# Embedding gather, three interaction layers and a three-layer output tower

A Trainium2 kernel in raw Bass, and a series of changes to it. Each change is traced through the code, then its result is given.

Eight pairs of batch chunks go through three interaction layers, two pairs per trip of a loop that each engine runs for itself. The gpsimd queue gathers embedding rows. The scalar engine pads them into `emb_pad`, and the tensor engine turns them into PSUM, where they are split into three bf16 parts kept in `xp`. Matmuls with the 0/1 columns of `sel_sb` add the three parts in `xp` and replicate the sums into the three slots of `bc` in the order of `FILLS`, while other replicas come back by DMA through `x_dram`; vector and gpsimd products are then accumulated in `acc`. Summed layer outputs feed a tower of three matmul layers, and every cross-engine step is ordered by hand-written semaphore counts.

## The inputs

The reference program's inputs, by name, type and shape:

~~~text
dense_ctx: float32 [512, 16]
ids: int32 [512, 32]
tbl_0: float32 [1250, 16]
tbl_1: float32 [125000, 16]
tbl_2: float32 [125000, 16]
tbl_3: float32 [1000, 16]
tbl_4: float32 [1000, 16]
tbl_5: float32 [12500, 16]
tbl_6: float32 [12500, 16]
tbl_7: float32 [1250, 16]
tbl_8: float32 [12500, 16]
tbl_9: float32 [12500, 16]
tbl_10: float32 [12500, 16]
tbl_11: float32 [12500, 16]
tbl_12: float32 [12500, 16]
tbl_13: float32 [125000, 16]
tbl_14: float32 [12500, 16]
tbl_15: float32 [1250, 16]
tbl_16: float32 [125000, 16]
tbl_17: float32 [12500, 16]
tbl_18: float32 [1250, 16]
tbl_19: float32 [1250, 16]
tbl_20: float32 [1000, 16]
tbl_21: float32 [125000, 16]
tbl_22: float32 [125000, 16]
tbl_23: float32 [12500, 16]
tbl_24: float32 [1000, 16]
tbl_25: float32 [1250, 16]
tbl_26: float32 [1000, 16]
tbl_27: float32 [12500, 16]
tbl_28: float32 [1250, 16]
tbl_29: float32 [1000, 16]
tbl_30: float32 [1250, 16]
tbl_31: float32 [12500, 16]
W_top1: float32 [208, 512]
b_top1: float32 [512]
W_top2: float32 [512, 256]
b_top2: float32 [256]
W_top3: float32 [256, 1]
L0_rec_W0: float32 [32, 32, 64]
L0_rec_W1: float32 [32, 64, 64]
L0_rec_W2: float32 [32, 64, 64]
~~~

## The kernel

This version passes the check below.

~~~python
from contextlib import ExitStack
import numpy as np
import concourse.bass as bass
from concourse import mybir
F32 = mybir.dt.float32
BF16 = mybir.dt.bfloat16
I32 = mybir.dt.int32
ALU = mybir.AluOpType
ACT = mybir.ActivationFunctionType
AX_X = mybir.AxisListType.X
B, M, D, H = 512, 32, 16, 64
P = 128
CH = 512
PAIR = 2 * CH
S = PAIR // D
DC = D // 2
NP = B // S
NR = NP // 2
FH = M // 2
OUT1, OUT2, NCTX = 512, 256, 16
T1 = 5
FLAT = T1 - 1
T2 = M * H // P
PARTS = 3
DMA_TILES = (3, 4, 5, 6, 7, 8, 9, 10, 11, 12, 13, 14, 15)
KEPT_TILES = tuple(t for t in range(T2) if t not in DMA_TILES)
ORDER2 = (3, 4, 6, 0, 5, 7, 9, 1, 8, 10, 12, 2, 11, 13, 14, 15)
ORDER3 = DMA_TILES + KEPT_TILES
POOL_TILES = {("L2", 0): (5, 8, 11), ("L3", 0): (5, 8, 11, 14, 0),
              ("L2", 1): (5, 8, 11), ("L3", 1): (5, 8, 11, 14, 0)}
DVE_SLOTS = 6
POOL_SLOTS = 4
BC_SLOTS = 3
GATHERS_FIRST = 11
PAD_AT, TURN_AT, HI_AT, REST_AT, MID_AT, LO_AT, KEEP_AT = 1, 3, 4, 7, 8, 9, 9
WARM_UPS = (16, 9, 12)
WARM_FROM = 7
AHEAD = (12, 13, 14)
TOWER2_AT, TOWER3_AT = (4, 7), 11
ADD_AT = 8
SUM3_AT = 4
def fill_order():
    order = []
    for j in range(2):
        order += [("bc", j, t) for t in ORDER2 if t in KEPT_TILES]
        order += [("rep", j + 1, 0)] + [("shift", j + 1, t) for t in range(FLAT)]
    return order + [("none", 2, 0)] * (-len(order) % BC_SLOTS)
FILLS = fill_order()
REAL_FILLS = [x for x in FILLS if x[0] != "none"]
FIRST_FILLS = 1 + FLAT
COPIES = [x for x in FILLS if x[0] in ("bc", "rep")]
PRODUCTS = [(layer, j, t) for j in range(2) for layer, order in (("L2", ORDER2), ("L3", ORDER3)) for t in order]
DVE_PRODUCTS = [x for x in PRODUCTS if x[2] not in POOL_TILES[x[:2]]]
POOL_PRODUCTS = [x for x in PRODUCTS if x[2] in POOL_TILES[x[:2]]]
assert len(AHEAD) == BC_SLOTS
assert len(DVE_PRODUCTS) % DVE_SLOTS == 0 and len(POOL_PRODUCTS) % POOL_SLOTS == 0
assert all(("L2", j, ORDER2[-1]) in DVE_PRODUCTS and ("L3", j, ORDER3[-1]) in DVE_PRODUCTS for j in range(2))
assert all(x in DVE_PRODUCTS for x in PRODUCTS if x[0] == "L2" and x[2] in KEPT_TILES)
def interaction_tower(nc, ids, starts, table, sel, ident, w0a, w0b, w1, w2, ctx_t,
                      wt1, bt1, wt2, bt2, wt3, x_dram, out):
    with ExitStack() as ctx:
        def sb(name, shape, dt=F32):
            return ctx.enter_context(nc.sbuf_tensor(name, shape, dt))
        def sem(name):
            return ctx.enter_context(nc.semaphore(name))
        idx = sb("idx", [P, FH], I32)
        starts_sb = sb("starts_sb", [P, FH], I32)
        rows = sb("rows", [P, FH], I32)
        emb = sb("emb", [P, 2, FH, D])
        emb_pad = sb("emb_pad", [P, DC, 2 * M])
        unread = sb("unread", [P, 2])
        sel_sb = sb("sel_sb", [PARTS * M, sel.shape[1]], BF16)
        id_sb = sb("id_sb", [P, S])
        x_hi = sb("x_hi", [2 * M, CH], BF16)
        x_mid = sb("x_mid", [2 * M, CH], BF16)
        x_lo = sb("x_lo", [2 * M, CH], BF16)
        x_rest = sb("x_rest", [2 * M, CH])
        xp = sb("xp", [PARTS * M, 2, PAIR], BF16)
        x_rep = sb("x_rep", [P, PAIR])
        first_rest = sb("first_rest", [2 * M, PAIR])
        x_all = sb("x_all", [2 * M, CH])
        x_swap = sb("x_swap", [2 * M, CH])
        x_bc = sb("x_bc", [P, T2, PAIR])
        xk1 = sb("xk1", [P, PAIR])
        xk2 = sb("xk2", [P, PAIR])
        z1 = sb("z1", [P, T1, PAIR])
        z = sb("z", [P, DVE_SLOTS, PAIR])
        zp = sb("zp", [P, POOL_SLOTS, PAIR])
        relu = sb("relu", [P, 2, CH])
        sums = sb("sums", [P, 3, B])
        w0_sb = sb("w0_sb", [P, T1, H])
        w0b_sb = sb("w0b_sb", [P, FLAT, H])
        w1_sb = sb("w1_sb", [P, T2, H])
        w2_sb = sb("w2_sb", [P, T2, H])
        wt1a_sb = sb("wt1a_sb", [P, OUT1])
        wt1b_sb = sb("wt1b_sb", [H + NCTX, OUT1])
        wt1c_sb = sb("wt1c_sb", [P, OUT1])
        wt2_sb = sb("wt2_sb", [P, OUT1 // P, OUT2])
        wt3_sb = sb("wt3_sb", [P, OUT2 // P])
        bt1_sb = sb("bt1_sb", [P, OUT1 // P])
        bt2_sb = sb("bt2_sb", [P, OUT2 // P])
        h_a = sb("h_a", [P, B])
        h_b = sb("h_b", [H + NCTX, B])
        h1 = z1[:, 0:2, :].rearrange("p a (c b) -> p (a c) b", b=B)
        h2 = z1[:, 2, :].rearrange("p (c b) -> p c b", b=B)
        upper = z1[0:H, 3:5, :].rearrange("p a (c b) -> p (a c) b", b=B)[:, 0:3, :]
        y_sb = z1[0:1, 4, B:2 * B]
        assert PARTS == 3 and PAIR == 2 * CH
        acc = ctx.enter_context(nc.psum_tensor("acc", [P, 2, CH], F32))
        bc = ctx.enter_context(nc.psum_tensor("bc", [P, BC_SLOTS, PAIR], F32))
        s_idx = sem("idx_loaded")
        s_zero = sem("padding_zeroed")
        s_rows = sem("rows_numbered")
        s_padded = sem("rows_padded")
        s_go = sem("gathers_may_start")
        s_nearly = sem("all_but_last_of_first_rows_gathered")
        s_gathered = sem("rows_gathered")
        s_const = sem("x_constants_loaded")
        s_w = sem("layer_weights_loaded")
        s_wt = sem("tower_weights_loaded")
        s_w0 = sem("w0_folded")
        s_first_turned = sem("first_pair_turned")
        s_first_hi = sem("first_pair_hi_split")
        s_first_rest = sem("first_pair_rest_left")
        s_first_mid = sem("first_pair_mid_split")
        s_first_lo = sem("first_pair_lo_split")
        s_turned = sem("rows_turned")
        s_hi = sem("hi_split")
        s_rest = sem("rest_left")
        s_mid = sem("mid_split")
        s_lo = sem("lo_split")
        s_xp = [sem(f"parts_in_place_{j}") for j in range(2)]
        s_fill = sem("psum_filled")
        s_copy = sem("replica_copied")
        s_all = sem("x_all_ready")
        s_swap = sem("x_swapped")
        s_dram = sem("x_in_dram")
        s_xd = {t: sem(f"replica_{t}_loaded") for t in DMA_TILES}
        s_z1 = sem("layer1_products")
        s_z = sem("products_by_vector")
        s_zp = sem("products_by_gpsimd")
        s_used = sem("vector_products_used")
        s_zp_used = sem("gpsimd_products_used")
        s_layer1 = sem("layer1_accumulated")
        s_xk = {n: sem(f"xk{n}_ready") for n in (1, 2)}
        s_relu = {n: sem(f"relu{n}_ready") for n in (1, 2, 3)}
        s_sum = sem("dims_summed")
        s_upper = sem("upper_moved")
        s_h = sem("tower_input_ready")
        s_m1 = sem("tower1_accumulated")
        s_h1 = sem("tower1_ready")
        s_m2 = sem("tower2_accumulated")
        s_h2 = sem("tower2_ready")
        s_m3 = sem("tower3_accumulated")
        s_y = sem("y_ready")
        s_out = sem("out_written")
        block = ctx.enter_context(nc.Block())
        def filled(r, kind, j, t=0):
            return FIRST_FILLS + r * len(REAL_FILLS) + REAL_FILLS.index((kind, j, t)) + 1
        def gathered(p):
            return 16 * (WARM_FROM + FH * p)
        def relu3_read(r, j):
            return pair(r, j) + 1
        def stored(p):
            return 16 * 2 * (p + 1)
        def swapped(p):
            return 16 * 4 * (p + 1)
        def copied(r, kind, j, t=0):
            return 1 + r * len(COPIES) + COPIES.index((kind, j, t)) + 1
        def product(r, layer, j, t):
            return r * len(DVE_PRODUCTS) + DVE_PRODUCTS.index((layer, j, t)) + 1
        def pool_product(r, layer, j, t):
            return r * len(POOL_PRODUCTS) + POOL_PRODUCTS.index((layer, j, t)) + 1
        def product1(r, j, t):
            return T1 * (2 * r + j) + t + 1
        def parts(r):
            return 16 * 2 * PARTS * (r + 1)
        def used(r, layer, j, t):
            return DVE_SLOTS + product(r, layer, j, t)
        def pair(r, j):
            return 2 * r + j + 1
        tower_parts = (slice(0, B - S), slice(B - S, B))
        first_three = bc[0:PARTS * M, FILLS.index(("shift", 2, 1)) % BC_SLOTS, :]
        def chunk(c):
            return slice(c * CH, (c + 1) * CH)
        def tower1_psum(n):
            return bc[:, n // 2, (n % 2) * B:(n % 2 + 1) * B]
        def fill_slot(kind, j, t=0):
            return FILLS.index((kind, j, t)) % BC_SLOTS
        def product_slot(layer, j, t):
            return DVE_PRODUCTS.index((layer, j, t)) % DVE_SLOTS
        def pool_slot(layer, j, t):
            return POOL_PRODUCTS.index((layer, j, t)) % POOL_SLOTS
        def wait_replica(eng, r, layer, j, t):
            if t in DMA_TILES:
                eng.wait_ge(s_xd[t], 16 * 2 * pair(r, j))
            else:
                eng.wait_ge(s_copy, copied(r, "bc", j, t))
        @block.sync
        def _(sp):
            def load_indices(p):
                for g in range(2):
                    sp.dma_start(idx[g * S:(g + 1) * S, :],
                                 ids.rearrange("(p s) (g f) -> p g s f", s=S, g=2)[p, g]).then_inc(s_idx, 16)
            def place_part(n, j):
                for c in range(2):
                    sp.dma_start(xp[n * M:(n + 1) * M, j, chunk(c)],
                                 (x_hi, x_mid, x_lo)[n][c * M:(c + 1) * M, :]).then_inc(s_xp[j], 16)
            load_indices(0)
            sp.dma_start(starts_sb[:], starts).then_inc(s_idx, 16)
            sp.dma_start(sel_sb[:], sel).then_inc(s_const, 16)
            for g in range(2):
                sp.dma_start(id_sb[g * S:(g + 1) * S, :], ident).then_inc(s_const, 16)
            sp.dma_start(w0_sb[:], w0a).then_inc(s_w, 16)
            sp.dma_start(w0b_sb[:], w0b).then_inc(s_w, 16)
            sp.dma_start(w1_sb[:], w1.rearrange("m h k -> (m h) k").rearrange("(t p) k -> p t k", p=P)
                         ).then_inc(s_w, 16)
            sp.dma_start(w2_sb[:], w2.rearrange("m h k -> (m h) k").rearrange("(t p) k -> p t k", p=P)
                         ).then_inc(s_w, 16)
            sp.dma_start(wt1a_sb[:], wt1[0:P, :]).then_inc(s_wt, 16)
            sp.dma_start(wt1b_sb[:], wt1[P:P + H + NCTX, :]).then_inc(s_wt, 16)
            for q in range(2):
                sp.dma_start(wt1c_sb[q * H:(q + 1) * H, :], wt1[P:P + H, :]).then_inc(s_wt, 16)
            sp.dma_start(wt2_sb[:], wt2.rearrange("(t p) n -> p t n", p=P)).then_inc(s_wt, 16)
            sp.dma_start(wt3_sb[:], wt3).then_inc(s_wt, 16)
            sp.dma_start(bt1_sb[:], bt1).then_inc(s_wt, 16)
            sp.dma_start(bt2_sb[:], bt2).then_inc(s_wt, 16)
            sp.dma_start(h_b[H:H + NCTX, :], ctx_t).then_inc(s_wt, 16)
            def store_x(p):
                sp.wait_ge(s_all, p + 1)
                for c in range(2):
                    sp.dma_start(x_dram[p, :, chunk(c)], x_all[c * M:(c + 1) * M, :]).then_inc(s_dram, 16)
            def swap_halves():
                for q in range(0, 2 * M, M):
                    for to, of in ((q, q + M // 2), (q + M // 2, q)):
                        sp.dma_start(x_swap[to:to + M // 2, :], x_all[of:of + M // 2, :]).then_inc(s_swap, 16)
            def load_replicas(p, t):
                for q in range(2):
                    row = x_dram[p, 2 * t + q:2 * t + q + 1, :]
                    sp.dma_start(x_bc[q * H:(q + 1) * H, t, :], row.to_broadcast([H, PAIR])
                                 ).then_inc(s_xd[t], 16)
            sp.wait_ge(s_rows, 1)
            load_indices(1)
            store_x(0)
            swap_halves()
            sp.wait_ge(s_dram, stored(0))
            for t in DMA_TILES:
                load_replicas(0, t)
            def pass_(r, j, load, more):
                p = 2 * r + j
                if load:
                    sp.wait_ge(s_rows, p + 2)
                    load_indices(p + 2)
                if not more:
                    return
                for n, s_part in enumerate((s_hi, s_mid, s_lo)):
                    sp.wait_ge(s_part, p + 1)
                    place_part(n, 1 - j)
                store_x(p + 1)
                sp.wait_ge(s_dram, stored(p + 1))
                swap_halves()
                for t in DMA_TILES:
                    if ("L3", j, t) in DVE_PRODUCTS:
                        sp.wait_ge(s_z, product(r, "L3", j, t))
                    else:
                        sp.wait_ge(s_zp, pool_product(r, "L3", j, t))
                    load_replicas(p + 1, t)
            with sp.Fori(0, NR - 1) as r:
                for j in range(2):
                    pass_(r, j, True, True)
            pass_(NR - 1, 0, False, True)
            sp.wait_ge(s_y, 2)
            sp.dma_start(out.rearrange("b n -> n b"), y_sb).then_inc(s_out, 16)
            sp.wait_ge(s_out, 16)
        @block.gpsimd
        def _(pool):
            def number_rows(p):
                pool.wait_ge(s_idx, 16 * (2 * p + 3))
                nc.gpsimd.tensor_tensor(rows[:], idx[:], starts_sb[:], ALU.add).then_inc(s_rows, 1)
            def gather(j, first, last, s_done=s_gathered):
                for f in range(first, last):
                    nc.gpsimd.indirect_dma_start(
                        emb[:, j, f, :], None, table,
                        bass.IndirectOffsetOnAxis(rows[:, f:f + 1], axis=0)).then_inc(s_done, 16)
            def multiply(r, layer, j):
                xk, s_ready = (xk1, s_xk[1]) if layer == "L2" else (xk2, s_xk[2])
                pool.wait_ge(s_ready, 4 * pair(r, j))
                for which, _, t in [x for x in POOL_PRODUCTS if x[:2] == (layer, j)]:
                    wait_replica(pool, r, layer, j, t)
                    pool.wait_ge(s_zp_used, pool_product(r, layer, j, t))
                    nc.gpsimd.tensor_tensor(zp[:, pool_slot(layer, j, t), :], x_bc[:, t, :], xk[:],
                                            ALU.mult).then_inc(s_zp, 1)
            def pass_(r, j, more):
                multiply(r, "L2", j)
                if more:
                    p = 2 * r + j + 2
                    pool.wait_ge(s_gathered, gathered(p - 1))
                    number_rows(p)
                    pool.wait_ge(s_padded, 2 * (p - 1))
                    pool.wait_ge(s_rows, p + 1)
                    nc.gpsimd.sem_inc(s_go, 1)
                    gather(j, 0, GATHERS_FIRST)
                multiply(r, "L3", j)
                if more:
                    gather(j, GATHERS_FIRST, FH)
            number_rows(0)
            pool.wait_ge(s_rows, 1)
            gather(0, 0, FH - WARM_FROM, s_nearly)
            gather(0, FH - WARM_FROM, FH)
            pool.wait_ge(s_gathered, gathered(0))
            pool.wait_ge(s_nearly, 16 * (FH - WARM_FROM))
            number_rows(1)
            pool.wait_ge(s_rows, 2)
            gather(1, 0, FH)
            with pool.Fori(0, NR - 1) as r:
                for j in range(2):
                    pass_(r, j, True)
            for j in range(2):
                pass_(NR - 1, j, False)
        @block.scalar
        def _(act):
            def copy_bc(r, j, t):
                act.wait_ge(s_z, product(r, "L2", j, t))
                nc.scalar.activation(x_bc[:, t, :], bc[:, fill_slot("bc", j, t), :], ACT.Copy).then_inc(s_copy, 1)
            def copy_rep(r, j):
                act.wait_ge(s_fill, filled(r, "rep", j))
                nc.scalar.activation(x_rep[:], bc[:, fill_slot("rep", j), :], ACT.Copy).then_inc(s_copy, 1)
            def pad(j):
                padded = emb_pad[:].rearrange("p d (c g f) -> p g d c f", c=2, g=2)
                for g in range(2):
                    nc.scalar.activation(padded[g * S:(g + 1) * S, g, :, :, :],
                                         emb[g * S:(g + 1) * S, j, :, :].rearrange("p f (c d) -> p d c f", c=2),
                                         ACT.Copy).then_inc(s_padded, 1)
            def split_hi(n, at):
                act.wait_ge(s_turned, n)
                nc.scalar.activation(x_hi[:], acc[0:2 * M, at, :], ACT.Copy).then_inc(s_hi, 1)
            def keep_x(at):
                nc.scalar.activation(x_all[:], acc[0:2 * M, at, :], ACT.Copy).then_inc(s_all, 1)
            def split_mid(n):
                act.wait_ge(s_rest, n)
                nc.scalar.activation(x_mid[:], x_rest[:], ACT.Copy).then_inc(s_mid, 1)
            def evacuate(layer, at):
                if layer < 3:
                    xk = (xk1, xk2)[layer - 1]
                    for c in range(2):
                        for half in range(2):
                            nc.scalar.activation(xk[half * H:(half + 1) * H, c * CH:(c + 1) * CH],
                                                 acc[c * H:(c + 1) * H, at, :], ACT.Relu).then_inc(s_xk[layer], 1)
                nc.scalar.activation(relu[:, at, :], acc[:, at, :], ACT.Relu).then_inc(s_relu[layer], 1)
            def move_upper(part):
                act.wait_ge(s_sum, 3 * NP - 2 + part)
                cols, layers = tower_parts[part], slice(0, 3 - part)
                nc.scalar.activation(upper[:, layers, cols], sums[H:P, layers, cols], ACT.Copy).then_inc(s_upper, 1)
            def tower1(part):
                cols = tower_parts[part]
                for n in range(OUT1 // P):
                    act.wait_ge(s_m1, (OUT1 // P) * part + n + 1)
                    nc.scalar.activation(h1[:, n, cols], tower1_psum(n)[:, cols], ACT.Relu,
                                         bias=bt1_sb[:, n:n + 1]).then_inc(s_h1, 1)
            def tower2_and_3(part):
                cols = tower_parts[part]
                for n in range(OUT2 // P):
                    act.wait_ge(s_m2, (OUT2 // P) * part + n + 1)
                    nc.scalar.activation(h2[:, n, cols], bc[:, 2, n * B:(n + 1) * B][:, cols], ACT.Relu,
                                         bias=bt2_sb[:, n:n + 1]).then_inc(s_h2, 1)
                act.wait_ge(s_m3, part + 1)
                nc.scalar.activation(y_sb[:, cols], acc[0:1, 0, cols], ACT.Copy).then_inc(s_y, 1)
            def pass_(r, j, more, last=False):
                for n, t in enumerate(ORDER2):
                    if t in KEPT_TILES:
                        copy_bc(r, j, t)
                    if last and n == 7:
                        move_upper(0)
                    if more and n == PAD_AT:
                        act.wait_ge(s_gathered, gathered(2 * r + j + 1))
                        pad(1 - j)
                    if more and n == HI_AT:
                        split_hi(pair(r, j), 1 - j)
                    if more and n == MID_AT:
                        split_mid(pair(r, j))
                    if more and n == KEEP_AT:
                        act.wait_ge(s_rest, pair(r, j))
                        act.wait_ge(s_dram, stored(2 * r + j))
                        act.wait_ge(s_swap, swapped(2 * r + j))
                        keep_x(1 - j)
                if more:
                    copy_rep(r, j + 1)
                act.wait_ge(s_used, used(r, "L2", j, ORDER2[-1]))
                evacuate(2, j)
                if more:
                    act.wait_ge(s_layer1, 2 * pair(r, j + 1))
                    evacuate(1, 1 - j)
                if last:
                    act.wait_ge(s_wt, 16 * 9)
                    tower1(0)
                    move_upper(1)
                    tower2_and_3(0)
                act.wait_ge(s_used, used(r, "L3", j, ORDER3[-1]))
                evacuate(3, j)
            nc.scalar.sem_inc(s_relu[3], 1)
            act.wait_ge(s_zero, 1)
            nc.scalar.activation(unread[:, 1:2], unread[:, 0:1], ACT.Copy)
            act.wait_ge(s_nearly, 16 * (FH - WARM_FROM))
            act.wait_ge(s_gathered, gathered(0))
            pad(0)
            for c in range(2):
                act.wait_ge(s_first_turned, c + 1)
                nc.scalar.activation(xp[0:PARTS * M, 0, chunk(c)], first_three[:, chunk(c)], ACT.Copy
                                     ).then_inc(s_first_hi, 1)
            for c in range(2):
                act.wait_ge(s_first_rest, c + 1)
                nc.scalar.activation(xp[0:2 * M, 0, chunk(c)], first_rest[:, chunk(c)], ACT.Copy
                                     ).then_inc(s_first_mid, 1)
            for c in range(2):
                kept = nc.scalar.activation(x_all[c * M:(c + 1) * M, :], first_three[0:M, chunk(c)], ACT.Copy)
            kept.then_inc(s_all, 1)
            copy_rep(-1, 2)
            act.wait_ge(s_layer1, 2)
            evacuate(1, 0)
            with act.Fori(0, NR - 1) as r:
                for j in range(2):
                    pass_(r, j, True)
            pass_(NR - 1, 0, True)
            pass_(NR - 1, 1, False, True)
            tower1(1)
            tower2_and_3(1)
        @block.vector
        def _(dve):
            def subtract_hi(n, at):
                dve.wait_ge(s_hi, n)
                nc.vector.tensor_tensor(x_rest[:], acc[0:2 * M, at, :], x_hi[:], ALU.subtract).then_inc(s_rest, 1)
            def split_lo(n):
                dve.wait_ge(s_mid, n)
                nc.vector.tensor_tensor(x_lo[:], x_rest[:], x_mid[:], ALU.subtract).then_inc(s_lo, 1)
            def sum_dims(layer, n, j, p):
                dve.wait_ge(s_relu[layer], n)
                nc.vector.tensor_reduce(sums[:, layer - 1, bass.ts(p, S)],
                                        relu[:, j, :].rearrange("p (d b) -> p b d", b=S),
                                        AX_X, ALU.add).then_inc(s_sum, 1)
            def multiply1(r, j):
                dve.wait_ge(s_copy, copied(r, "rep", j))
                for t in range(FLAT):
                    dve.wait_ge(s_fill, filled(r, "shift", j, t))
                    nc.vector.tensor_tensor(z1[:, t, :], bc[:, fill_slot("shift", j, t), :], x_rep[:],
                                            ALU.mult).then_inc(s_z1, 1)
                dve.wait_ge(s_all, 2 * r + j + 1)
                dve.wait_ge(s_swap, swapped(2 * r + j))
                nc.vector.tensor_tensor(z1[0:2 * M, FLAT, 0:CH], x_all[:], x_swap[:], ALU.mult).then_inc(s_z1, 1)
            def multiply(r, layer, j, t):
                dve.wait_ge(s_used, product(r, layer, j, t))
                out_z = z[:, product_slot(layer, j, t), :]
                if layer == "L2" and t in KEPT_TILES:
                    dve.wait_ge(s_fill, filled(r, "bc", j, t))
                    x = bc[:, fill_slot("bc", j, t), :]
                else:
                    wait_replica(dve, r, layer, j, t)
                    x = x_bc[:, t, :]
                nc.vector.tensor_tensor(out_z, x, (xk1 if layer == "L2" else xk2)[:], ALU.mult).then_inc(s_z, 1)
            def add_chunks(part):
                dve.wait_ge(s_upper, part + 1)
                dve.wait_ge(s_sum, 3 * NP - 2 + part)
                cols = tower_parts[part]
                for n, dst in list(enumerate((h_a[0:H, cols], h_a[H:P, cols], h_b[0:H, cols])))[:3 - part]:
                    nc.vector.tensor_tensor(dst, sums[0:H, n, cols], upper[:, n, cols], ALU.add).then_inc(s_h, 1)
            def layer2(r, j, steps, turn=False):
                if 0 in steps:
                    dve.wait_ge(s_xk[1], 4 * pair(r, j))
                for n in steps:
                    if ("L2", j, ORDER2[n]) in DVE_PRODUCTS:
                        multiply(r, "L2", j, ORDER2[n])
                    if turn and n == REST_AT:
                        subtract_hi(pair(r, j), 1 - j)
                    if turn and n == LO_AT:
                        split_lo(pair(r, j))
            def layers1_and_3(r, j, more):
                if more:
                    multiply1(r, j + 1)
                dve.wait_ge(s_xk[2], 4 * pair(r, j))
                for n, t in enumerate(ORDER3):
                    if ("L3", j, t) in DVE_PRODUCTS:
                        multiply(r, "L3", j, t)
                    if n == 1:
                        sum_dims(2, pair(r, j), j, 2 * r + j)
                    if more and n == 4:
                        sum_dims(1, pair(r, j + 1), 1 - j, 2 * r + j + 1)
                    if not more and n == ADD_AT:
                        add_chunks(1)
            def round_(r, more):
                layer2(r, 0, range(SUM3_AT + 1, T2), True)
                layers1_and_3(r, 0, True)
                layer2(r, 1, range(SUM3_AT + 1))
                sum_dims(3, relu3_read(r, 0), 0, 2 * r)
                layer2(r, 1, range(SUM3_AT + 1, T2), more)
                if not more:
                    add_chunks(0)
                layers1_and_3(r, 1, more)
                if more:
                    layer2(r + 1, 0, range(SUM3_AT + 1))
                sum_dims(3, relu3_read(r, 1), 1, 2 * r + 1)
            nc.vector.memset(unread[:], 0.0)
            nc.vector.memset(emb_pad[:], 0.0).then_inc(s_zero, 1)
            dve.wait_ge(s_w, 16 * 4)
            for q, rows, t in ((M, M, 0), (2 * M, 2 * M, 0), (0, M, 1)):
                w, wb = w0_sb[q:q + rows, t:FLAT, :], w0b_sb[q:q + rows, t:, :]
                nc.vector.tensor_tensor(w, w, wb, ALU.add).then_inc(s_w0, 1)
            for c in range(2):
                dve.wait_ge(s_first_hi, c + 1)
                nc.vector.tensor_tensor(first_rest[:, chunk(c)], first_three[0:2 * M, chunk(c)],
                                        xp[0:2 * M, 0, chunk(c)], ALU.subtract).then_inc(s_first_rest, 1)
            for c in range(2):
                dve.wait_ge(s_first_mid, c + 1)
                nc.vector.tensor_tensor(xp[0:M, 0, chunk(c)], first_rest[0:M, chunk(c)],
                                        xp[0:M, 0, chunk(c)], ALU.subtract).then_inc(s_first_lo, 1)
            multiply1(-1, 2)
            layer2(0, 0, range(SUM3_AT + 1))
            sum_dims(1, 1, 0, 0)
            with dve.Fori(0, NR - 1) as r:
                round_(r, True)
            round_(NR - 1, False)
        @block.tensor
        def _(pe):
            def keep_warm(times, unused):
                for _ in range(times):
                    nc.tensor.matmul(unused, sel_sb[:, 0:P], sel_sb[:, 0:CH], start=True, stop=True)
            def turn_first_pair():
                pe.wait_ge(s_padded, 2)
                for c in range(2):
                    for dd, part in np.ndindex(DC, PARTS):
                        q = c * DC + dd
                        mm = nc.tensor.matmul(first_three[part * M:(part + 1) * M, q * S:(q + 1) * S],
                                              emb_pad[:, dd, c * M:(c + 1) * M], id_sb[:], start=True, stop=True)
                    mm.then_inc(s_first_turned, 1)
            def turn(p, at):
                pe.wait_ge(s_padded, 2 * (p + 1))
                for dd in range(DC):
                    mm = nc.tensor.matmul(acc[0:2 * M, at, dd * S:(dd + 1) * S], emb_pad[:, dd, :],
                                          id_sb[:], start=True, stop=True)
                mm.then_inc(s_turned, 1)
            def replicate(slot, kind, j, t):
                n = {"rep": 0, "shift": 1 + t, "bc": 1 + FLAT + t}[kind]
                for c in range(2):
                    mm = nc.tensor.matmul(bc[:, slot, c * CH:(c + 1) * CH], sel_sb[:, n * P:(n + 1) * P],
                                          xp[:, j % 2, c * CH:(c + 1) * CH], start=True, stop=True)
                mm.then_inc(s_fill, 1)
            def fill(r, n):
                if FILLS[n % len(FILLS)][0] == "none":
                    return
                before = n - BC_SLOTS
                if FILLS[before][0] == "none":
                    before -= BC_SLOTS
                kind, j, t = FILLS[before]
                if kind in ("bc", "rep"):
                    pe.wait_ge(s_copy, copied(r, kind, j, t))
                if kind == "shift":
                    pe.wait_ge(s_z1, product1(r, j, t))
                kind, j, t = FILLS[n % len(FILLS)]
                if kind == "rep":
                    pe.wait_ge(s_xp[j % 2], parts(r))
                replicate(n % BC_SLOTS, kind, j, t)
            def fill_after(r, kind, j, t, more):
                n = FILLS.index((kind, j, t)) + BC_SLOTS
                if more or n < FILLS.index(("rep", 2, 0)):
                    fill(r, n)
            def accumulate(zt, w, at, first, last):
                for c in range(2):
                    mm = nc.tensor.matmul(acc[c * H:(c + 1) * H, at, :], w, zt[:, chunk(c)],
                                          start=first, stop=last)
                return mm
            def accumulate_flat(j):
                for c in range(2):
                    rows = slice(c * M, (c + 1) * M)
                    nc.tensor.matmul(acc[c * H:(c + 1) * H, j % 2, :], w0_sb[rows, FLAT, :],
                                     z1[rows, FLAT, 0:CH], start=False, stop=True).then_inc(s_layer1, 1)
            def layer23(r, layer, j, t, n):
                w = (w1_sb if layer == "L2" else w2_sb)[:, t, :]
                if (layer, j, t) in DVE_PRODUCTS:
                    pe.wait_ge(s_z, product(r, layer, j, t))
                    zt, s_done = z[:, product_slot(layer, j, t), :], s_used
                else:
                    pe.wait_ge(s_zp, pool_product(r, layer, j, t))
                    zt, s_done = zp[:, pool_slot(layer, j, t), :], s_zp_used
                accumulate(zt, w, j, n == 0, n == T2 - 1).then_inc(s_done, 1)
            def layer1(r, j, more):
                fill_after(r, "rep", j, 0, more)
                for t in range(FLAT):
                    pe.wait_ge(s_z1, product1(r, j, t))
                    accumulate(z1[:, t, :], w0_sb[:, t, :], j % 2, t == 0, False)
                    fill_after(r, "shift", j, t, more)
                pe.wait_ge(s_z1, product1(r, j, FLAT))
                accumulate_flat(j)
                if j == 2:
                    for n, (kind, _, _) in enumerate(FILLS):
                        if kind == "none":
                            fill(r, n + BC_SLOTS)
            def tower1(part):
                cols = tower_parts[part]
                below = slice(H if part else 0, H + NCTX)
                pe.wait_ge(s_h, 3 + 2 * part)
                for n in range(OUT1 // P):
                    dst = tower1_psum(n)[:, cols]
                    nc.tensor.matmul(dst, wt1a_sb[:, n * P:(n + 1) * P], h_a[:, cols], start=True, stop=False)
                    mm = nc.tensor.matmul(dst, wt1b_sb[below, n * P:(n + 1) * P], h_b[below, cols], start=False,
                                          stop=(part == 0))
                    if part == 0:
                        mm.then_inc(s_m1, 1)
            def tower1_last_pair():
                cols = tower_parts[1]
                pe.wait_ge(s_sum, 3 * NP)
                for n in range(OUT1 // P):
                    nc.tensor.matmul(tower1_psum(n)[:, cols], wt1c_sb[:, n * P:(n + 1) * P], sums[:, 2, cols],
                                     start=False, stop=True).then_inc(s_m1, 1)
            def tower2(part, n):
                cols = tower_parts[part]
                for c in range(OUT1 // P):
                    pe.wait_ge(s_h1, (OUT1 // P) * part + c + 1)
                    mm = nc.tensor.matmul(bc[:, 2, n * B:(n + 1) * B][:, cols], wt2_sb[:, c, n * P:(n + 1) * P],
                                          h1[:, c, cols], start=(c == 0), stop=(c == OUT1 // P - 1))
                mm.then_inc(s_m2, 1)
            def tower3(part):
                cols = tower_parts[part]
                for c in range(OUT2 // P):
                    pe.wait_ge(s_h2, (OUT2 // P) * part + c + 1)
                    mm = nc.tensor.matmul(acc[0:1, 0, cols], wt3_sb[:, c:c + 1], h2[:, c, cols],
                                          start=(c == 0), stop=(c == OUT2 // P - 1))
                mm.then_inc(s_m3, 1)
            def pass_(r, j, more, last=False):
                pe.wait_ge(s_relu[1], pair(r, j))
                for n, t in enumerate(ORDER2):
                    layer23(r, "L2", j, t, n)
                    if t in KEPT_TILES and FILLS[FILLS.index(("bc", j, t)) + BC_SLOTS][0] == "bc":
                        fill_after(r, "bc", j, t, more)
                    if n in AHEAD and (more or j == 0):
                        fill(r, FILLS.index(("rep", j + 1, 0)) + AHEAD.index(n))
                    if not last and n == TURN_AT:
                        pe.wait_ge(s_relu[3], relu3_read(r, j - 1))
                        turn(2 * r + j + 1, 1 - j)
                if not last:
                    pe.wait_ge(s_all, 2 * r + j + 2)
                    layer1(r, j + 1, more)
                if last:
                    pe.wait_ge(s_wt, 16 * 9)
                    pe.wait_ge(s_copy, copied(r, "bc", j, KEPT_TILES[-1]))
                    tower1(0)
                pe.wait_ge(s_relu[2], pair(r, j))
                for n, t in enumerate(ORDER3):
                    layer23(r, "L3", j, t, n)
                    if last and n in TOWER2_AT:
                        tower2(0, TOWER2_AT.index(n))
                    if last and n == TOWER3_AT:
                        tower3(0)
            pe.wait_ge(s_const, 16 * 3)
            pe.wait_ge(s_nearly, 16 * (FH - WARM_FROM))
            keep_warm(WARM_UPS[0], bc[:, 0, 0:CH])
            turn_first_pair()
            keep_warm(WARM_UPS[1], bc[:, 0, 0:CH])
            pe.wait_ge(s_first_lo, 2)
            for n, (kind, j, t) in enumerate(FILLS):
                if (kind, j) == ("rep", 2) or (kind, j) == ("shift", 2) and t < BC_SLOTS - 1:
                    if (kind, t) == ("shift", 1):
                        pe.wait_ge(s_all, 1)
                    mm = replicate(n % BC_SLOTS, kind, j, t)
            pe.wait_ge(s_w, 16 * 4)
            pe.wait_ge(s_w0, 3)
            nc.tensor.sem_inc(s_used, DVE_SLOTS)
            nc.tensor.sem_inc(s_zp_used, POOL_SLOTS)
            layer1(-1, 2, True)
            keep_warm(WARM_UPS[2], acc[:, 1, :])
            with pe.Fori(0, NR - 1) as r:
                for j in range(2):
                    pass_(r, j, True)
            pass_(NR - 1, 0, False)
            pass_(NR - 1, 1, False, True)
            tower1(1)
            tower1_last_pair()
            for n in range(OUT2 // P):
                tower2(1, n)
            tower3(1)
def selections():
    q = np.arange(P)
    rows = [q % M]
    rows += [(q % M + 4 * t + q // M) % M for t in range(FLAT)]
    rows += [2 * t + q // H for t in range(T2)]
    return np.concatenate([(np.arange(PARTS * M)[:, None] % M == r[None, :]) for r in rows], axis=1)
def kernel(**inputs):
    import ml_dtypes
    import concourse.bacc as bacc
    from concourse.bass_utils import run_bass_kernel_spmd
    nc = bacc.Bacc("TRN2", target_bir_lowering=False, num_devices=1)
    arrays = {}
    def give(name, a):
        a = np.ascontiguousarray(a)
        arrays[name] = a
        return nc.dram_tensor(name, a.shape, mybir.dt.from_np(a.dtype), kind="ExternalInput").ap()
    w0 = np.asarray(inputs["L0_rec_W0"])
    m = np.arange(M)
    shift = np.arange(M // 2 + 1)[:, None]
    direct = w0[m[None, :], (m[None, :] + shift) % M]
    mirror = w0[(m[None, :] + shift) % M, m[None, :]]
    tiled = [a[:16].reshape(4, P, H).transpose(1, 0, 2) for a in (direct, mirror)]
    last = direct[M // 2, np.arange(P) % M][:, None, :]
    starts = np.cumsum([0] + [inputs[f"tbl_{f}"].shape[0] for f in range(M - 1)]).astype(np.int32)
    args = [
        give("ids_dram", inputs["ids"]),
        give("starts_dram", np.repeat(starts.reshape(2, FH), S, axis=0)),
        give("table_dram", np.concatenate([inputs[f"tbl_{f}"] for f in range(M)], axis=0)),
        give("sel_dram", selections().astype(ml_dtypes.bfloat16)),
        give("ident_dram", np.eye(S, dtype=np.float32)),
        give("w0a_dram", np.concatenate([tiled[0], last], axis=1)),
        give("w0b_dram", tiled[1]),
        give("w1_dram", inputs["L0_rec_W1"]),
        give("w2_dram", inputs["L0_rec_W2"]),
        give("ctx_dram", np.asarray(inputs["dense_ctx"]).T),
        give("wt1_dram", inputs["W_top1"]),
        give("bt1_dram", np.asarray(inputs["b_top1"]).reshape(OUT1 // P, P).T),
        give("wt2_dram", inputs["W_top2"]),
        give("bt2_dram", np.asarray(inputs["b_top2"]).reshape(OUT2 // P, P).T),
        give("wt3_dram", np.asarray(inputs["W_top3"]).reshape(OUT2 // P, P).T),
    ]
    out = nc.dram_tensor("out_dram", (B, 1), F32, kind="ExternalOutput").ap()
    x_dram = nc.dram_tensor("x_dram", (NP, M, PAIR), F32).ap()
    interaction_tower(nc, *args, x_dram, out)
    return run_bass_kernel_spmd(nc, [arrays], core_ids=[0]).results[0]["out_dram"]
~~~

## The check

Each version is built for the chip and then run in the instruction-level simulator with its race detector on. The run must end, and the outputs must be finite and agree with the reference within bounds. A version can fail by a data race (a PSUM bank conflict among them), a semaphore race, a deadlock, NaN or inf, wrong values, a read of memory that it has not written, or a refusal by the build. The simulator fills memory that was never written with NaN and refuses most reads of bytes that still belong to an earlier tile.

## Change 1, to the kernel above

~~~diff
--- before.py
+++ after.py
@@ -22,12 +22,12 @@
 FLAT = T1 - 1
 T2 = M * H // P
 PARTS = 3
-DMA_TILES = (3, 4, 5, 6, 7, 8, 9, 10, 11, 12, 13, 14, 15)
+DMA_TILES = (2, 3, 4, 5, 6, 7, 8, 9, 10, 11, 12, 13, 14, 15)
 KEPT_TILES = tuple(t for t in range(T2) if t not in DMA_TILES)
-ORDER2 = (3, 4, 6, 0, 5, 7, 9, 1, 8, 10, 12, 2, 11, 13, 14, 15)
+ORDER2 = (2, 3, 4, 0, 5, 6, 7, 1, 8, 9, 10, 12, 11, 13, 14, 15)
 ORDER3 = DMA_TILES + KEPT_TILES
-POOL_TILES = {("L2", 0): (5, 8, 11), ("L3", 0): (5, 8, 11, 14, 0),
-              ("L2", 1): (5, 8, 11), ("L3", 1): (5, 8, 11, 14, 0)}
+POOL_TILES = {("L2", 0): (5, 8, 11), ("L3", 0): (4, 7, 10, 13, 0),
+              ("L2", 1): (5, 8, 11), ("L3", 1): (4, 7, 10, 13, 0)}
 DVE_SLOTS = 6
 POOL_SLOTS = 4
 BC_SLOTS = 3
@@ -399,7 +399,6 @@
                 evacuate(3, j)
             nc.scalar.sem_inc(s_relu[3], 1)
             act.wait_ge(s_zero, 1)
-            nc.scalar.activation(unread[:, 1:2], unread[:, 0:1], ACT.Copy)
             act.wait_ge(s_nearly, 16 * (FH - WARM_FROM))
             act.wait_ge(s_gathered, gathered(0))
             pad(0)
@@ -543,24 +542,26 @@
                                           xp[:, j % 2, c * CH:(c + 1) * CH], start=True, stop=True)
                 mm.then_inc(s_fill, 1)
             def fill(r, n):
-                if FILLS[n % len(FILLS)][0] == "none":
-                    return
-                before = n - BC_SLOTS
+                before, r_before = n - BC_SLOTS, r
                 if FILLS[before][0] == "none":
                     before -= BC_SLOTS
+                if before < 0:
+                    before, r_before = before + len(FILLS), r - 1
                 kind, j, t = FILLS[before]
-                if kind in ("bc", "rep"):
-                    pe.wait_ge(s_copy, copied(r, kind, j, t))
                 if kind == "shift":
-                    pe.wait_ge(s_z1, product1(r, j, t))
+                    pe.wait_ge(s_z1, product1(r_before, j, t))
+                else:
+                    pe.wait_ge(s_copy, copied(r_before, kind, j, t))
                 kind, j, t = FILLS[n % len(FILLS)]
                 if kind == "rep":
                     pe.wait_ge(s_xp[j % 2], parts(r))
                 replicate(n % BC_SLOTS, kind, j, t)
             def fill_after(r, kind, j, t, more):
                 n = FILLS.index((kind, j, t)) + BC_SLOTS
-                if more or n < FILLS.index(("rep", 2, 0)):
-                    fill(r, n)
+                next_kind, next_j, _ = FILLS[n % len(FILLS)]
+                if next_kind == "bc" or next_kind == "shift" and kind != "bc" and next_j == j:
+                    if more or n < FILLS.index(("rep", 2, 0)):
+                        fill(r, n)
             def accumulate(zt, w, at, first, last):
                 for c in range(2):
                     mm = nc.tensor.matmul(acc[c * H:(c + 1) * H, at, :], w, zt[:, chunk(c)],
@@ -590,7 +591,7 @@
                 accumulate_flat(j)
                 if j == 2:
                     for n, (kind, _, _) in enumerate(FILLS):
-                        if kind == "none":
+                        if kind == "none" and FILLS[(n + BC_SLOTS) % len(FILLS)][0] == "bc":
                             fill(r, n + BC_SLOTS)
             def tower1(part):
                 cols = tower_parts[part]
@@ -627,7 +628,7 @@
                 pe.wait_ge(s_relu[1], pair(r, j))
                 for n, t in enumerate(ORDER2):
                     layer23(r, "L2", j, t, n)
-                    if t in KEPT_TILES and FILLS[FILLS.index(("bc", j, t)) + BC_SLOTS][0] == "bc":
+                    if t in KEPT_TILES:
                         fill_after(r, "bc", j, t, more)
                     if n in AHEAD and (more or j == 0):
                         fill(r, FILLS.index(("rep", j + 1, 0)) + AHEAD.index(n))
~~~

The change moves tile 2 to `DMA_TILES`, reorders the products, drops the scalar copy of `unread`, and rewrites `fill`, `fill_after` and their callers. Two things are to be checked: whether `fill` waits for the last reader of the slot's previous entry, across rounds too, and whether `AHEAD`, `fill_after` and the initial fills together replicate each real entry of `FILLS` once and in order.

With two kept tiles `FILLS` has 15 entries: `bc` at 0, 1, 7 and 8, `rep` at 2 and 9, `shift` at 3 to 6 and 10 to 13, `none` at 14. A `shift` slot is read by `multiply1`, which raises `s_z1`. A `rep` slot is read by `copy_rep`, and a `bc` slot by the vector product and then by `copy_bc`, which waits for that product; both raise `s_copy`. `fill` waits on the matching count, so the last reader is covered. For `n` = 2 the entry before is `none`; `before` goes from -1 to -4 and becomes 11 of round `r - 1`, also in slot 2.

`AHEAD` fills 2, 3, 4 and later 9, 10, 11. `layer1` fills 5 to 8, then 12, 13, 15 and 16, the last two being entries 0 and 1 of the next round. Entry 17 is a `rep`, which the new test passes over. The initial fills supply 9, 10, 11, so all 14 real entries come once, in the order that `filled` counts.

Verdict: it passes the check.

Result: the version passed the check.

## Change 2, to the kernel above

~~~diff
--- before.py
+++ after.py
@@ -33,8 +33,8 @@
 BC_SLOTS = 3
 GATHERS_FIRST = 11
 PAD_AT, TURN_AT, HI_AT, REST_AT, MID_AT, LO_AT, KEEP_AT = 1, 3, 4, 7, 8, 9, 9
-WARM_UPS = (16, 9, 12)
-WARM_FROM = 7
+WARM_UPS = (14, 9, 12)
+WARM_FROM = 6
 AHEAD = (12, 13, 14)
 TOWER2_AT, TOWER3_AT = (4, 7), 11
 ADD_AT = 8
~~~

The change lowers `WARM_FROM` from 7 to 6 and the first entry of `WARM_UPS` from 16 to 14. Two things are to be checked: whether the increments of `s_nearly` and `s_gathered` by `gather` match every wait through `gathered` and `FH - WARM_FROM`, and whether the first `keep_warm` touches only loaded `sel_sb` and a part of `bc` that holds no live data.

`gather(0, 0, FH - WARM_FROM, s_nearly)` now issues 10 gathers, and 10 * 16 = 160 is what the gpsimd, scalar and tensor streams wait for as `16 * (FH - WARM_FROM)`. The other 6 gathers of the first pair raise `s_gathered` to 96, which is `gathered(0)` = 16 * 6. The next pair adds 16 gathers, 256, and `gathered(1)` = 16 * 22 = 352. Inside `pass_` the split is 11 and 5, again 256 per pair. Each new batch is issued after a wait for `gathered(p - 1)`, so no early increment can fill an older count.

The first `keep_warm` stands behind `pe.wait_ge(s_const, 16 * 3)`. `sel_sb` contributes 16 and the two halves of `id_sb` 32, so 48 means that all three loads have landed. The 14 matmuls write `bc[:, 0, 0:CH]`, in slot 0. `first_three` is in slot 13 % 3 = 1 and is written afterwards. Slot 0 is first needed for `("shift", 2, 0)`, index 12, whose later matmuls overwrite the warm-up output.

Verdict: it passes the check.

Result: the version passed the check.

## Change 3, on top of change 1

~~~diff
--- before.py
+++ after.py
@@ -22,12 +22,12 @@
 FLAT = T1 - 1
 T2 = M * H // P
 PARTS = 3
-DMA_TILES = (2, 3, 4, 5, 6, 7, 8, 9, 10, 11, 12, 13, 14, 15)
+DMA_TILES = (1, 2, 3, 4, 5, 6, 7, 8, 9, 10, 11, 12, 13, 14, 15)
 KEPT_TILES = tuple(t for t in range(T2) if t not in DMA_TILES)
-ORDER2 = (2, 3, 4, 0, 5, 6, 7, 1, 8, 9, 10, 12, 11, 13, 14, 15)
+ORDER2 = (1, 2, 3, 0, 5, 4, 6, 7, 8, 9, 10, 12, 11, 13, 14, 15)
 ORDER3 = DMA_TILES + KEPT_TILES
-POOL_TILES = {("L2", 0): (5, 8, 11), ("L3", 0): (4, 7, 10, 13, 0),
-              ("L2", 1): (5, 8, 11), ("L3", 1): (4, 7, 10, 13, 0)}
+POOL_TILES = {("L2", 0): (5, 8, 11), ("L3", 0): (3, 6, 9, 12, 15),
+              ("L2", 1): (5, 8, 11), ("L3", 1): (3, 6, 9, 12, 15)}
 DVE_SLOTS = 6
 POOL_SLOTS = 4
 BC_SLOTS = 3
@@ -399,6 +399,7 @@
                 evacuate(3, j)
             nc.scalar.sem_inc(s_relu[3], 1)
             act.wait_ge(s_zero, 1)
+            nc.scalar.activation(unread[:, 1:2], unread[:, 0:1], ACT.Copy)
             act.wait_ge(s_nearly, 16 * (FH - WARM_FROM))
             act.wait_ge(s_gathered, gathered(0))
             pad(0)
~~~

The change moves tile 1 to `DMA_TILES`, reorders the products, picks new gpsimd tiles and restores the scalar copy of `unread`. Two things are to be checked: whether `fill` and `fill_after` replicate each entry of the shorter `FILLS` once, into a slot already read, and whether `keep_warm` leaves the slot of `first_three` untouched between `turn_first_pair` and its last read.

One kept tile gives `FILLS` 12 entries and no `none`: `bc` at 0 and 6, `rep` at 1 and 7, `shift` at 2 to 5 and 8 to 11. `AHEAD` fills 1, 2, 3 and 7, 8, 9. `layer1` fills 4, 5, 6 and then 10, 11, 12, which is entry 0 of the next round. Each comes once, and `fill` waits for the slot's earlier entry, in round `r - 1` for 1 and 2. That place holds.

`first_three` takes the slot of `("shift", 2, 1)`, index 9, and 9 % 3 = 0. `turn_first_pair` writes it and releases the scalar copy of `chunk(0)` with the first `s_first_turned`. The tensor engine goes on to `keep_warm(WARM_UPS[1], bc[:, 0, 0:CH])` with no wait between. Its nine matmuls write the bank that holds `chunk(0)`, while nothing shows that the scalar read of it has ended. The Trainium skill's page "PSUM — Partial Sum Buffer" calls this a bank collision. With `start=True` they also overwrite the turned rows that the vector subtraction needs.

Verdict: it fails with a data race.

Result: the version failed with a data race.

~~~text
PsumBankConflict: PSUM bank conflict (core 0): PE WRITE(bc) and the earlier Activation READ(bc) both use PSUM bank 2, partitions 0-31, and nothing orders them: the earlier instruction is Activation instruction #4 and engine PE is only synchronized with Activation instructions through #3. Two engines may not access one 2048-byte PSUM bank within the same 32-partition quadrant at the same time, reads included and whether or not their bytes overlap (here partitions 0-95 on Activation and 0-127 on PE): the bank is one single-ported RAM per partition and the hardware does not arbitrate. On trn2 the NEFF runs to completion and NRT reports TRAINIUM_NC_ERROR_TYPE_PSUM_COLLISION (NRT_EXEC_COMPLETED_WITH_ERR, code 1004), a colliding read can return corrupted data and a colliding Activation or DVE write is mostly dropped; measured for every pairing of a PE write, an Activation read or write and a DVE read or write in one block, clean across quadrants and across banks. Order the two with a semaphore wait, or put them on different banks. (neuron-cc's scheduler fences such pairs, in a pass concourse does not run; Tile serializes the accesses to each PSUM bank.)
[cut]
~~~

## Change 4, on top of change 1

~~~diff
--- before.py
+++ after.py
@@ -399,6 +399,7 @@
                 evacuate(3, j)
             nc.scalar.sem_inc(s_relu[3], 1)
             act.wait_ge(s_zero, 1)
+            nc.scalar.activation(unread[:, 1:2], unread[:, 0:1], ACT.Copy)
             act.wait_ge(s_nearly, 16 * (FH - WARM_FROM))
             act.wait_ge(s_gathered, gathered(0))
             pad(0)
@@ -591,7 +592,7 @@
                 accumulate_flat(j)
                 if j == 2:
                     for n, (kind, _, _) in enumerate(FILLS):
-                        if kind == "none" and FILLS[(n + BC_SLOTS) % len(FILLS)][0] == "bc":
+                        if kind == "none":
                             fill(r, n + BC_SLOTS)
             def tower1(part):
                 cols = tower_parts[part]
@@ -628,7 +629,7 @@
                 pe.wait_ge(s_relu[1], pair(r, j))
                 for n, t in enumerate(ORDER2):
                     layer23(r, "L2", j, t, n)
-                    if t in KEPT_TILES:
+                    if t in KEPT_TILES and FILLS[FILLS.index(("bc", j, t)) + BC_SLOTS][0] == "bc":
                         fill_after(r, "bc", j, t, more)
                     if n in AHEAD and (more or j == 0):
                         fill(r, FILLS.index(("rep", j + 1, 0)) + AHEAD.index(n))
~~~

The change restores the scalar copy of `unread`, the unconditional `fill` after a `"none"` entry in `layer1`, and the `"bc"` successor test before `fill_after`. Two things are to be checked: whether that test in `pass_` skips no needed fill, and whether the entry filled after `"none"` has its part of `xp` written and is replicated nowhere else.

The `bc` entries stand at 0, 1, 7 and 8 of the 15 in `FILLS`, and three places on stand 3, 4, 10 and 11, all `shift`. The restored test is false each time, so `fill_after` is not called there. Its own condition asks `kind != "bc"` for a `shift`, so it would have filled nothing. `AHEAD` fills 2, 3, 4 and 9, 10, 11, and no fill is lost.

The single `none` stands at 14. At the end of `layer1(-1, 2, True)` the loop calls `fill(-1, 17)`, and 17 % 15 = 2 is `("rep", 1, 0)`. Its guard waits for `s_xp[1]` at `parts(-1)` = 0, which holds nothing back, and `replicate` reads `xp[:, 1, ...]`. So far only `xp[..., 0, ...]` has been written. Half 1 comes from `place_part(n, 1 - j)` after `s_hi`, which needs `turn(1, 1)`, and the tensor engine issues that later, in `pass_`. The matmul reads unwritten memory. `AHEAD` also replicates the entry again, a fault in the `s_fill` count that is met only afterwards.

Verdict: it reads memory that it has not written, or goes out of bounds.

Result: the version read memory that it had not written, or went out of bounds.

~~~text
RuntimeError: Attempt to read data for sbuf tensor xp (id: 18) accessed memory that's uninitialized
~~~

## Change 5, on top of change 2

~~~diff
--- before.py
+++ after.py
@@ -68,7 +68,6 @@
         rows = sb("rows", [P, FH], I32)
         emb = sb("emb", [P, 2, FH, D])
         emb_pad = sb("emb_pad", [P, DC, 2 * M])
-        unread = sb("unread", [P, 2])
         sel_sb = sb("sel_sb", [PARTS * M, sel.shape[1]], BF16)
         id_sb = sb("id_sb", [P, S])
         x_hi = sb("x_hi", [2 * M, CH], BF16)
@@ -132,6 +131,8 @@
         s_xp = [sem(f"parts_in_place_{j}") for j in range(2)]
         s_fill = sem("psum_filled")
         s_copy = sem("replica_copied")
+        s_rep_half = sem("half_of_x_rep_written")
+        s_rep = sem("x_rep_ready")
         s_all = sem("x_all_ready")
         s_swap = sem("x_swapped")
         s_dram = sem("x_in_dram")
@@ -166,7 +167,7 @@
         def swapped(p):
             return 16 * 4 * (p + 1)
         def copied(r, kind, j, t=0):
-            return 1 + r * len(COPIES) + COPIES.index((kind, j, t)) + 1
+            return r * len(COPIES) + COPIES.index((kind, j, t)) + 1
         def product(r, layer, j, t):
             return r * len(DVE_PRODUCTS) + DVE_PRODUCTS.index((layer, j, t)) + 1
         def pool_product(r, layer, j, t):
@@ -180,7 +181,8 @@
         def pair(r, j):
             return 2 * r + j + 1
         tower_parts = (slice(0, B - S), slice(B - S, B))
-        first_three = bc[0:PARTS * M, FILLS.index(("shift", 2, 1)) % BC_SLOTS, :]
+        first_three = bc[0:PARTS * M, FILLS.index(("shift", 2, BC_SLOTS - 1)) % BC_SLOTS, :]
+        not_yet_filled = bc[:, FILLS.index(("shift", 2, 0)) % BC_SLOTS, 0:CH]
         def chunk(c):
             return slice(c * CH, (c + 1) * CH)
         def tower1_psum(n):
@@ -399,7 +401,6 @@
                 evacuate(3, j)
             nc.scalar.sem_inc(s_relu[3], 1)
             act.wait_ge(s_zero, 1)
-            nc.scalar.activation(unread[:, 1:2], unread[:, 0:1], ACT.Copy)
             act.wait_ge(s_nearly, 16 * (FH - WARM_FROM))
             act.wait_ge(s_gathered, gathered(0))
             pad(0)
@@ -497,7 +498,6 @@
                 if more:
                     layer2(r + 1, 0, range(SUM3_AT + 1))
                 sum_dims(3, relu3_read(r, 1), 1, 2 * r + 1)
-            nc.vector.memset(unread[:], 0.0)
             nc.vector.memset(emb_pad[:], 0.0).then_inc(s_zero, 1)
             dve.wait_ge(s_w, 16 * 4)
             for q, rows, t in ((M, M, 0), (2 * M, 2 * M, 0), (0, M, 1)):
~~~

The change removes `unread` and its uses, declares `s_rep_half`, `s_rep` and `not_yet_filled`, drops the leading 1 from `copied`, and moves `first_three` to another slot of `bc`. Two things are to be checked: whether `copied` equals the count of `s_copy` after the named copy, and whether the initial `replicate` calls leave the slot of `first_three` alone until its last read.

`COPIES` has 8 entries, the last being `rep` of j = 2, so `copied(-1, "rep", 2)` is now -8 + 7 + 1 = 0, while `copy_rep(-1, 2)` brings `s_copy` to 1. Every wait through `copied` passes one copy early, and `multiply1(-1, 2)` does not wait for `x_rep`. That product still waits for `s_fill` at 2, behind the first replicas, so the next fault is met first.

`first_three` now takes the slot of `("shift", 2, 2)`, 14 % 3 = 2. The initial loop starts with `("rep", 2, 0)`, and 11 % 3 = 2 as well. In front of it stands `pe.wait_ge(s_first_lo, 2)`; the wait for `s_all` comes only at `("shift", 1)`. `s_first_lo` follows the two `s_first_mid` copies, after which the scalar engine still reads `first_three[0:M, chunk(c)]` twice for `x_all`. The `rep` matmul of chunk 0 writes the bank that the first of these reads uses, with nothing between them. By the Trainium skill's page "PSUM — Partial Sum Buffer" the hardware does not arbitrate this, so it is a race.

Verdict: it fails with a data race.

Result: the version failed with a data race.

~~~text
PsumBankConflict: PSUM bank conflict (core 0): PE WRITE(bc) and the earlier Activation READ(bc) both use PSUM bank 6, partitions 0-31, and nothing orders them: the earlier instruction is Activation instruction #7 and engine PE is only synchronized with Activation instructions through #6. Two engines may not access one 2048-byte PSUM bank within the same 32-partition quadrant at the same time, reads included and whether or not their bytes overlap (here partitions 0-31 on Activation and 0-127 on PE): the bank is one single-ported RAM per partition and the hardware does not arbitrate. On trn2 the NEFF runs to completion and NRT reports TRAINIUM_NC_ERROR_TYPE_PSUM_COLLISION (NRT_EXEC_COMPLETED_WITH_ERR, code 1004), a colliding read can return corrupted data and a colliding Activation or DVE write is mostly dropped; measured for every pairing of a PE write, an Activation read or write and a DVE read or write in one block, clean across quadrants and across banks. Order the two with a semaphore wait, or put them on different banks. (neuron-cc's scheduler fences such pairs, in a pass concourse does not run; Tile serializes the accesses to each PSUM bank.)
[cut]
~~~
